# A change to a kernel

A Trainium2 kernel in raw Bass. Each change is traced through the code before it is run; then its result is given, and at the end why.

## The inputs

From the reference program:

~~~python
kernel_name = 'mk_xattn_ffn_d2_seqx_r4_27c215'
~~~

The reference program's inputs, by name, type and shape:

~~~text
x: float32 [16, 256, 256]
ctx_2048: float32 [16, 256, 512]
itok_Bx1_68_817: int32 [16, 1]
mask_BxS2_if0: int32 [16, 256]
L0_xattn_b: float32 [256]
L0_ffn_ln1_w: float32 [256]
L0_ffn_ln1_b: float32 [256]
L0_ffn_ln2_w: float32 [256]
L0_ffn_ln2_b: float32 [256]
L0_ffn_Wqkv: float32 [256, 768]
L0_ffn_bqkv: float32 [768]
L0_ffn_Wo: float32 [256, 256]
L0_ffn_bo: float32 [256]
L0_ffn_gate_W: float32 [256, 8]
L0_ffn_fc1_w: float32 [8, 1024, 256]
L0_ffn_fc1_b: float32 [8, 1024]
L0_ffn_fc2_w: float32 [8, 256, 1024]
L0_ffn_fc2_b: float32 [8, 256]
L1_xattn_W_in: float32 [256, 256]
L1_xattn_b_in: float32 [256]
L1_xattn_g_res: float32 [256]
L1_xattn_g_init: float32 [512]
L1_ffn_kernel: bfloat16 [256, 256]
L1_ffn_input_scale: float32 [1]
L1_ffn_kernel_scale: float32 [1]
L1_ffn_bias: bfloat16 [256]
~~~

## The kernel

This version passes the check below. Parts that the changes do not touch are left out, as marked.

~~~python
import math
from contextlib import ExitStack
import concourse.bass as bass
from concourse import mybir
F32 = mybir.dt.float32
BF16 = mybir.dt.bfloat16
I32 = mybir.dt.int32
U32 = mybir.dt.uint32
ALU = mybir.AluOpType
ACT = mybir.ActivationFunctionType
AX = mybir.AxisListType
P = 128
B, S, D = 16, 256, 256
DC = 512
H, DH = 16, 16
NT = B * S // P
QT = S // P
# ... lines 18 to 38 left out
        self.sem, self.names, self.n = sem, names.split(), len(names.split())
    def at(self, name, b):
        return b * self.n + self.names.index(name) + 1
class Turn:
# ... lines 43 to 45 left out
    def b(self, lag):
        return self.i - lag
    def on(self, lag):
        return self.loop or 0 <= self.i - lag < B
# ... lines 50 to 70 left out
def attention_phase(nc, io, keep, sem):
# ... lines 72 to 75 left out
    res, gap, place, base, cf, cb = (keep[n] for n in ("res", "gap", "place", "base", "cf", "cb"))
    xs = keep["xs"]
    rows, kext, any4, lncol = keep["rows"], keep["kext"], keep["any4"], keep["lncol"]
    with ExitStack() as ctx:
        def sb(name, shape, dt=F32):
            return ctx.enter_context(nc.sbuf_tensor(name, shape, dt))
        ctxb = sb("ctxb", [P, QT, DC])
# ... lines 83 to 117 left out
        tb = [ctx.enter_context(nc.psum_tensor(f"tb{n}", [P, 512], F32)) for n in range(2)]
        s1 = [ctx.enter_context(nc.psum_tensor(f"s1_{n}", [P, 2, S], F32)) for n in range(2)]
        s2 = [ctx.enter_context(nc.psum_tensor(f"s2_{n}", [P, 2, S], F32)) for n in range(2)]
        ob = ctx.enter_context(nc.psum_tensor("ob", [P, 4, S], F32))
# ... lines 122 to 146 left out
        def passed(eng, steps, name, t, lag, back=0):
            if t.ref - lag - back >= 0:
                eng.wait_ge(steps.sem, steps.at(name, t.b(lag) - back))
                if t.loop and (eng is nc.gpsimd or eng is nc.vector and name in ("stats", "stats2")):
                    eng.sem_inc(s_seen[eng.engine], 1)
# ... lines 152 to 173 left out
        def parity(b):
            return bass.ds(b % 2, 1)
        TOK = lambda t, lag: bass.ds(t.b(lag) * QT, QT)
        block = ctx.enter_context(nc.Block())
        n_load = 3
        @block.sync
        def _(sp):
            def load_ctx(t, lag):
                passed(sp, XD0, "stats", t, lag, 1)
                sp.dma_start(res[:, TOK(t, lag), :], io["x"][bass.ds(t.b(lag), 1)].rearrange("o (t p) d -> p (o t) d", p=P)).then_inc(s_x, 16)
                passed(sp, XD0, "klo", t, lag, 1)
                passed(sp, XP1, "v", t, lag, 1)
                sp.dma_start(ctxb[:], io["ctx"][bass.ds(t.b(lag), 1)].rearrange("o (t p) d -> p (o t) d", p=P)).then_inc(s_ctx, 16)
            load_ctx(Turn(0), 0)
            for dst, src in (
                (wqkv[:], io["wqkv"].rearrange("(k p) n -> p k n", p=P)),
                (wo[:], io["wo"].rearrange("(k p) n -> p k n", p=P)),
                (wgate[:], io["wgate"].rearrange("(k p) n -> p k n", p=P)),
            ):
                sp.dma_start(dst, src).then_inc(s_load, 16)
            load_ctx(Turn(1), 0)
            sp.wait_ge(s_set, 2)
            spare = NTILE - TOPK * B * S // SLOTS
            for n in range(spare):
                sp.dma_start(xs[E * REGION + n * SLOTS:E * REGION + (n + 1) * SLOTS, :].rearrange("(s p) d -> p s d", p=P),
                             empty[:].unsqueeze(1).broadcast_to((P, ST, D))).then_inc(s_empty, 16)
            with sp.Fori(2, B) as b:
                load_ctx(Turn(b, 2), 0)
            sp.wait_ge(s_empty, 16 * spare)
        @block.gpsimd
        def _(pool):
# ... lines 205 to 217 left out
            def x_norm(t, lag):
                r = rs["x"]
                passed(pool, XD0, "aggr", t, lag)
                pool.tensor_scalar(r[:, 0, :], mv["x"][:, :, 1], EPS, None, ALU.add).then_inc(XP0.sem, 1)
# ... lines 222 to 224 left out
                pool.tensor_tensor(r[:, 2, :], r[:, 1, :], any4[:, bass.ds(t.b(lag), 1)].broadcast_to((P, QT)), ALU.mult).then_inc(XP0.sem, 1)
# ... lines 226 to 233 left out
            def x_kext(t, lag):
                src = kext[:, bass.ds(t.b(lag), 1), :, :]
                for tt in range(QT):
                    last = pool.tensor_copy(ks["x"][:, tt, :, 48:52], src[:, :, tt, :].broadcast_to((P, H, 4)))
                last.then_inc(XP0.sem, 1)
            def x_v(t, lag):
# ... lines 240 to 242 left out
                pool.tensor_copy(v1["x"][:, :, :, 0:DH],
                                 ctxb[:, :, D:DC].rearrange("p t (h d) -> p t h d", h=H)).then_inc(XP1.sem, 1)
            def x_sum(t, lag):
                t_wait_read(pool, t, "x_back1", lag)
                pool.tensor_tensor(res[:, TOK(t, lag), :], res[:, TOK(t, lag), :], att["x"][:], ALU.add).then_inc(XP1.sem, 1)
            def c_norm(t, lag):
                r, v = rs["c"], mv["c"][:, :, 1]
                passed(pool, CD1, "aggr", t, lag)
                pool.tensor_scalar(r[:, 0, :], v, EPS, None, ALU.add).then_inc(CP1.sem, 1)
# ... lines 252 to 254 left out
                pool.tensor_tensor(r[:, 2, :], r[:, 1, :], r[:, 1, :], ALU.mult).then_inc(CP1.sem, 1)
                passed(pool, CP1, "r1sq", t, lag)
                pool.tensor_tensor(r[:, 3, :], r[:, 2, :], v, ALU.mult).then_inc(CP1.sem, 1)
                passed(pool, CP1, "v2", t, lag)
                pool.tensor_scalar(r[:, 4, :], r[:, 3, :], EPS, None, ALU.add).then_inc(CP1.sem, 1)
# ... lines 260 to 262 left out
                pool.tensor_tensor(r[:, 6, :], r[:, 5, :], r[:, 1, :], ALU.mult).then_inc(CP1.sem, 1)
            def c_norm2(t, lag):
                passed(pool, CD2, "aggr2", t, lag)
                pool.tensor_scalar(rs2[:, 0, :], mv2[:, :, 1], EPS, None, ALU.add).then_inc(CP2.sem, 1)
                passed(pool, CP2, "veps2", t, lag)
                pool.tensor_tensor(rs2[:, 1, :], rs2[:, 0, :], halfneg[:], ALU.pow).then_inc(CP2.sem, 1)
            def c_sum(t, lag):
                t_wait_read(pool, t, "c_wo", lag)
                pool.tensor_tensor(res[:, TOK(t, lag), :], res[:, TOK(t, lag), :], xp[:], ALU.add).then_inc(CP2.sem, 1)
            def r_scatter(t, lag):
                passed(pool, RD, "placeu", t, lag)
                for k in range(TOPK):
                    for tt in range(QT):
                        n = k * QT + tt
                        pool.indirect_dma_start(xs[:, :], bass.IndirectOffsetOnAxis(placeu[:, n:n + 1], 0), xh2[:, tt, :], None)\
                            .then_inc(s_rows, 16)
            def turn(t):
                if t.on(0):
                    x_v(t, 0)
                if t.on(1):
                    c_norm(t, 1)
                if t.on(3):
                    r_scatter(t, 3)
                if t.on(1):
                    split_copies("c", t, 1, "kq")
                if t.on(-1):
# ... lines 289 to 291 left out
                if t.on(2):
                    c_norm2(t, 2)
                    c_sum(t, 2)
                if t.on(0):
# ... lines 296 to 299 left out
        def _(act):
# ... lines 301 to 340 left out
            def c_xt(t, lag):
                t_wait_full(act, t, "c_xt", lag)
                src = tb[bank_of["c_xt"]][:].rearrange("p (k s) -> p k s", k=KD)
                for k in range(KD):
                    last = act.activation(nxt[:, k, :], src[:, k, :], ACT.Identity, scale=lncol[:, 0, k:k + 1], bias=lncol[:, 1, k:k + 1])
# ... lines 346 to 354 left out
            def turn(t):
                x, c1, c2, x_next = t.on(0), t.on(1), t.on(2), t.on(-1)
# ... lines 357 to 393 left out
        def _(v):
            v.wait_ge(s_set, 2)
            def stats(k, t, lag):
# ... lines 397 to 400 left out
                for tt in range(QT):
                    last = v.bn_stats(st[k][:, tt, :], res[:, bass.ds(t.b(lag) * QT + tt, 1), :].rearrange("p o d -> p (o d)"))
# ... lines 403 to 408 left out
            def x_q(t, lag):
                passed(v, XP0, "rq", t, lag)
                passed(v, XA0, "qhi", t, lag, 1)
                for tt in range(QT):
                    last = v.tensor_scalar(qf["x"][:, tt, :], res[:, bass.ds(t.b(lag) * QT + tt, 1), :], mv["x"][:, tt, 0:1],
                                           rs["x"][:, 2, tt:tt + 1], ALU.subtract, ALU.mult)
# ... lines 415 to 446 left out
            def normalize(k, t, lag, tiles):
                for qq in tiles:
# ... lines 449 to 455 left out
                    v.tensor_tensor(att[k][:, qq, :].rearrange("p (h d) -> p h d", h=H), view[:, :, 0:DH],
                                    rden[k][:, qq, :].unsqueeze(2).broadcast_to((P, H, DH)), ALU.mult).then_inc(t_free[bank_of[name]], 1)
# ... lines 458 to 461 left out
            def c_center(t, lag, dst, factor):
                if factor == 6:
                    passed(v, CP1, "r12", t, lag)
                for tt in range(QT):
                    last = v.tensor_scalar(dst[:, :, tt, :], res[:, bass.ds(t.b(lag) * QT + tt, 1), :], mv["c"][:, tt, 0:1],
                                           rs["c"][:, factor, tt:tt + 1], ALU.subtract, ALU.mult)
                last.then_inc(CD1.sem, 1)
            def c_nt(t, lag):
# ... lines 470 to 472 left out
                for k in range(KD):
                    last = v.tensor_scalar(n2[:, k, :], src[:, k, :], lncol[:, 2, k:k + 1], lncol[:, 3, k:k + 1], ALU.mult, ALU.add)
# ... lines 475 to 480 left out
            def c_xp(t, lag):
                t_wait_full(v, t, "c_wo", lag)
                passed(v, CP2, "x2", t, lag, 1)
                v.tensor_tensor(xp[:].rearrange("p t d -> p (t d)").unsqueeze(1), tb[bank_of["c_wo"]][:].unsqueeze(1),
                                xin[:, parity(t.b(lag))].rearrange("p o t d -> p o (t d)"), ALU.add).then_inc(t_free[bank_of["c_wo"]], 1)
# ... lines 486 to 495 left out
            def c_xh2(t, lag):
# ... lines 497 to 499 left out
                for tt in range(QT):
                    last = v.tensor_scalar(xh2[:, tt, :], xp[:, tt, :], mv2[:, tt, 0:1], rs2[:, 1, tt:tt + 1], ALU.subtract, ALU.mult)
                last.then_inc(CD2.sem, 1)
            def r_choose(t, lag, piece):
# ... lines 504 to 520 left out
                if piece == 3:
                    passed(v, RD, "idf", t, lag)
                    v.tensor_tensor(chosen[:].rearrange("p k t e -> p (k t) e"),
                                    cf[:, CF_IOTA:CF_IOTA + E].unsqueeze(1).broadcast_to((P, TOPK * QT, E)),
                                    idf[:].rearrange("p k t -> p (k t)").unsqueeze(2).broadcast_to((P, TOPK * QT, E)), ALU.is_equal).then_inc(RD.sem, 1)
                    passed(v, RD, "chosen", t, lag)
                    v.tensor_tensor(hot[:], chosen[:, 0], chosen[:, 1], ALU.add).then_inc(RD.sem, 1)
            def r_place(t, lag, piece):
                if piece == 0:
# ... lines 530 to 532 left out
                    v.tensor_tensor(rank[:], cnt[:, 0:QT, :], base[:].unsqueeze(1).broadcast_to((P, QT, E)), ALU.add).then_inc(RD.sem, 1)
                    passed(v, RD, "rank", t, lag)
                    v.tensor_tensor(base[:], cnt[:, QT, :], base[:], ALU.add).then_inc(t_free[bank_of["r_cnt"]], 1)
                    for k in range(TOPK):
                        last = v.tensor_tensor(picked[:, k], chosen[:, k], rank[:], ALU.mult)
                    last.then_inc(RD.sem, 1)
                if piece == 1:
                    passed(v, RD, "picked", t, lag)
                    v.tensor_reduce(placef[:], picked[:].rearrange("p k t e -> p (k t) e"), AX.X, ALU.add).then_inc(RD.sem, 1)
                if piece == 2:
# ... lines 543 to 545 left out
                    v.tensor_scalar(placeu[:], placef[:], -1.0, None, ALU.add).then_inc(RD.sem, 1)
                    v.tensor_scalar(place[:, bass.ds(t.b(lag), 1), :], placef[:].unsqueeze(1), -1.0, None, ALU.add).then_inc(RD.sem, 1)
            def turn(t):
                x, c1, c2, r, x_next = t.on(0), t.on(1), t.on(2), t.on(3), t.on(-1)
# ... lines 550 to 559 left out
                for n in range(STEPS):
# ... lines 561 to 564 left out
                    if c1 and n == 4:
                        c_center(t, 1, xh[:].unsqueeze(1), 6)
                    if r and 6 <= n < 9:
                        r_place(t, 3, n - 6)
                    if c1 and n == 10:
                        c_center(t, 1, xin[:, parity(t.b(1))], 1)
# ... lines 571 to 613 left out
        def _(pe):
# ... lines 615 to 757 left out
            def turn(t):
                x, c1, c2 = t.on(0), t.on(1), t.on(2)
# ... lines 760 to 767 left out
                for n in range(STEPS):
# ... lines 769 to 774 left out
                    if t.on(3) and n == 4:
# ... lines 776 to 826 left out
def setup_phase(nc, io, keep, sem):
    cf, cb, rows, res = keep["cf"], keep["cb"], keep["rows"], keep["res"]
    kext, any4, kq, bounds = keep["kext"], keep["any4"], keep["kq"], keep["bounds"]
    with ExitStack() as ctx:
        def sb(name, shape, dt=F32):
            return ctx.enter_context(nc.sbuf_tensor(name, shape, dt))
# ... lines 833 to 844 left out
        ginit = sb("ginit", [P, D])
        ends = ctx.enter_context(nc.psum_tensor("ends", [P, QT, B], F32))
# ... lines 847 to 849 left out
        loads = (
            (cf[:], io["cf"]), (cb[:], io["cb"]),
            (rows_f[:], io["rows"].rearrange("(p n) -> p n", p=P)), (seq_i[:], io["seq"].partition_broadcast(P)),
            (bcol[:], io["b"]),
            (scales[:, 0:1], io["s_in"].partition_broadcast(P)), (scales[:, 1:2], io["s_k"].partition_broadcast(P)),
            (kw[:], io["kern"].rearrange("(k p) n -> p k n", p=P)),
            (len_i[:], io["lens"]),
            (ginit[:], io["ginit"].partition_broadcast(P)),
            (keep["bias"][:], io["bias"].partition_broadcast(P)),
            (keep["lncol"][:], io["lncol"]),
        )
        block = ctx.enter_context(nc.Block())
        @block.sync
        def _(sp):
            for dst, src in loads:
                sp.dma_start(dst, src).then_inc(s_load, 16)
            sp.wait_ge(s_dve, 5)
            for part in range(3):
                sp.dma_start(rows_d[part].rearrange("(p n) -> p n", p=P), rows_m[:, part, :]).then_inc(s_parts, 16)
            sp.wait_ge(s_parts, 48)
            sp.dma_start(rows[:], rows_d[:, :]).then_inc(s_parts, 16)
            sp.wait_ge(s_parts, 64)
# ... lines 872 to 879 left out
        def _(v):
# ... lines 881 to 892 left out
            after(v.tensor_scalar(any4[:], seq_f[:], 0.0, DH ** -0.5, ALU.is_gt, ALU.mult))
# ... lines 894 to 899 left out
            for tt in range(QT):
                after(v.tensor_scalar(msk[:, tt, :], seq_f[:], cf[:, CF_ROW + tt:CF_ROW + tt + 1], NEG_BIG, ALU.is_le, ALU.mult))
                for part in range(3):
                    after(v.tensor_scalar(kext[:, :, tt, part], any_f[:], bpf[:, part, tt:tt + 1], None, ALU.mult))
                after(v.tensor_tensor(kext[:, :, tt, 3], msk[:, tt, :], any_f[:], ALU.mult))
            after(v.tensor_copy(keep["base"][:], cf[:, CF_REG:CF_REG + E]))
            after(v.reciprocal(rscale[:], scales[:]))
            after(v.tensor_copy(keep["r_in"][:], rscale[:, 0:1]))
            after(v.tensor_tensor(keep["s_out"][:], scales[:, 0:1], scales[:, 1:2], ALU.mult))
            after(v.tensor_scalar(kwf[:], kw[:], rscale[:, 1:2], None, ALU.mult))
            after(v.tensor_single_scalar(kexp[:].bitcast(I32), kwf[:].bitcast(I32), 0x7F800000, op=ALU.bitwise_and))
            after(v.tensor_scalar(kbig[:], kexp[:], 2.0 ** -6, C20, ALU.max, ALU.mult))
            after(v.tensor_tensor(ksum[:], kwf[:], kbig[:], ALU.add))
            after(v.tensor_tensor(kq[:], ksum[:], kbig[:], ALU.subtract))
            after(v.tensor_scalar(keep["ginit"][:], ginit[:], math.exp(-PATCH_EPS), None, ALU.mult))
            v.wait_ge(s_ends, 1)
            after(v.tensor_scalar(bounds[:, 0], ends[:], -1.0, None, ALU.add))
            after(v.tensor_scalar(bounds[:, 1], ends[:], -1.0 + S, None, ALU.add))
def expert_phase(nc, io, keep, sem):
    cf, cb, rows, lncol, base, xs, ys = (keep[n] for n in ("cf", "cb", "rows", "lncol", "base", "xs", "ys"))
# ... lines 920 to 924 left out
    with ExitStack() as ctx:
        def sb(name, shape, dt=F32):
            return ctx.enter_context(nc.sbuf_tensor(name, shape, dt))
# ... lines 928 to 945 left out
        pt = ctx.enter_context(nc.psum_tensor("pt", [P, KD, SLOTS], F32))
        hb = [ctx.enter_context(nc.psum_tensor(f"hb{n}", [P, 512], F32)) for n in range(NH)]
        yb = [ctx.enter_context(nc.psum_tensor(f"yb{n}", [P, 512], F32)) for n in range(ST)]
# ... lines 949 to 955 left out
        block = ctx.enter_context(nc.Block())
# ... lines 957 to 968 left out
        def rows_of(a, r, n):
            return a[bass.ds(r, n), :].rearrange("(s p) d -> p s d", p=P)
        def weight_parts(e):
            one, rows_each = bass.ds(e, 1), CHUNK // D
            parts = [(io["fc1"][one, k * P:(k + 1) * P, :].rearrange("o p f -> p (o f)"), [w[:, one, k, :] for w in w1]) for k in range(KD)]
            for n in range(0, FT, rows_each):
                parts.append((io["fc2"][one, n * P:(n + rows_each) * P, :].rearrange("o (k p) d -> p (o k) d", p=P),
# ... lines 976 to 980 left out
        def pad(eng, experts):
            eng.wait_ge(s_zero, 1)
            eng.wait_ge(s_tab, FILLED)
            for e in experts:
                r = eng.value_load(pad_u[0:1, e:e + 1], min_val=e * REGION, max_val=e * REGION + B * S)
                eng.dma_start(rows_of(xs, r, SLOTS), zeros[:].unsqueeze(1).broadcast_to((P, ST, D))).then_inc(s_padded, 16)
        @block.sync
        def _(sp):
            for n, (src, _) in enumerate(weight_parts(0)):
                sp.dma_start(as_part(first[n], n), src).then_inc(s_first[n], 16)
            sp.dma_start(b1[:], io["fc1b"]).then_inc(s_b1, 16)
            pad(sp, range(0, E // 2))
            sp.wait_ge(s_padded, 16 * E)
            sp.wait_ge(s_tab, TABLE)
            def load_x(j, n, h):
                r = sp.value_load(row_u[0:1, bass.ds(j, 1)], min_val=0, max_val=NROWS - SLOTS)
                wait(sp, s_t, j - 1)
                sp.dma_start(xt[n][:], rows_of(xs, r, SLOTS)).then_inc(s_xt[n], 16)
            tiles_loop(sp, load_x)
            for n in range(2):
                sp.wait_ge(s_out[n], 16 * ((NTILE + 1 - n) // 2))
        @block.gpsimd
        def _(pool):
            pool.memset(zeros[:], 0.0).then_inc(s_zero, 1)
            def split_weights(e):
                for n, (src, (high, low)) in enumerate(weight_parts(e)):
                    done = e * (2 * PARTS) + 2 * n
                    got = as_part(wf[:], n).unsqueeze(1)
# ... lines 1009 to 1021 left out
        def _(act):
            act.activation(eg[:], keep["gap"][:], ACT.Exp).then_inc(s_eg, 1)
            pad(act, range(E // 2, E))
            for n, (_, (high, _)) in enumerate(weight_parts(0)):
                act.wait_ge(s_first[n], 16)
                act.activation(high, as_part(first[n], n).unsqueeze(1), ACT.Copy).then_inc(s_high0, 1)
# ... lines 1028 to 1034 left out
            def body(j, n, h):
                e = act.value_load(ex7[0:1, bass.ds(j, 1)], min_val=0, max_val=E - 1)
                for f in range(FT):
                    act.wait_ge(s_h, j * FT + f + 1)
                    wait(act, s_lo, j * FT + f + 1 - NH)
                    act.activation(hf[:, f % NH, :], hb[f % NH][:, 0:SLOTS], ACT.Gelu, bias=b1[:, bass.ds(e * FT + f, 1)]).then_inc(s_gelu, 1)
# ... lines 1041 to 1050 left out
        def _(v):
# ... lines 1052 to 1059 left out
            after(v.tensor_scalar(tiles_i[:], fill[:], float(SLOTS - 1), None, ALU.add))
            after(v.tensor_single_scalar(tiles_i[:], tiles_i[:], SLOTS.bit_length() - 1, op=ALU.arith_shift_right))
            after(v.tensor_copy(tiles[:], tiles_i[:]))
            after(v.tensor_tensor_scan(ends[:], one8[:], tiles[:], 0.0, ALU.mult, ALU.add))
            after(v.tensor_copy(starts[:, 0:1], cf[:, CF_REG:CF_REG + 1]))
            after(v.scalar_tensor_tensor(out=starts[:, 1:E + 1], in0=ends[:], scalar=-float(SLOTS), in1=cf[:, CF_REG + 1:CF_REG + E + 1],
                                         op0=ALU.mult, op1=ALU.add))
            number = cf[0:1, CF_IOTA:CF_IOTA + NTILE]
            after(v.tensor_tensor(ended, number.unsqueeze(2).broadcast_to((1, NTILE, E)),
                                  ends[0:1, :].unsqueeze(1).broadcast_to((1, NTILE, E)), ALU.is_ge))
            after(v.tensor_reduce(ex[:], ended, AX.X, ALU.add))
            after(v.tensor_tensor(is_ex[:], cf[0:1, CF_IOTA:CF_IOTA + E + 1].unsqueeze(1).broadcast_to((1, NTILE, E + 1)),
                                  ex[:].unsqueeze(2).broadcast_to((1, NTILE, E + 1)), ALU.is_equal))
            after(v.tensor_tensor(is_ex[:], is_ex[:], starts[0:1, :].unsqueeze(1).broadcast_to((1, NTILE, E + 1)), ALU.mult))
            after(v.tensor_reduce(row[:], is_ex[:], AX.X, ALU.add))
            after(v.scalar_tensor_tensor(out=row[:], in0=number, scalar=float(SLOTS), in1=row[:], op0=ALU.mult, op1=ALU.add))
# ... lines 1076 to 1078 left out
            for n, (_, (high, low)) in enumerate(weight_parts(0)):
                v.wait_ge(s_high0, n + 1)
                v.wait_ge(s_first[n], 16)
                v.tensor_tensor(low, as_part(first[n], n).unsqueeze(1), high, ALU.subtract).then_inc(s_split, 2)
            def weigh(j):
                v.wait_ge(s_t, j + 1)
                for k in range(KD):
                    last = v.tensor_scalar(nf[:, k, :], pt[:, k, :], lncol[:, 2, k:k + 1], lncol[:, 3, k:k + 1], ALU.mult, ALU.add)
# ... lines 1087 to 1103 left out
            after(v.tensor_scalar(den[:], eg[:], 1.0, None, ALU.add))
            after(v.reciprocal(keep["g1"][:], den[:]))
            after(v.tensor_tensor(keep["g2"][:], eg[:], keep["g1"][:], ALU.mult))
            place = keep["place"][:].rearrange("p b n -> p (b n)")
            after(v.tensor_scalar(shift[:], tiles[:], float(SLOTS), -float(REGION), ALU.mult, ALU.add))
            after(v.tensor_copy(moved, place))
            for e in range(1, E):
                after(v.tensor_scalar(move, place, float(e * REGION), shift[:, e - 1:e], ALU.is_ge, ALU.mult))
                after(v.tensor_tensor(moved, moved, move, ALU.add))
            after(v.tensor_copy(keep["place_y"][:].rearrange("p b n -> p (b n)"), moved))
        @block.tensor
        def _(pe):
            ones3, idf = cb[0:3, CB_ONE:CB_ONE + P], cf[:, CF_ID:CF_ID + P]
            def turn_tile(j, n, h):
                pe.wait_ge(s_xt[n], h * 16 + 16)
                wait(pe, s_nf, j)
                for k in range(KD):
                    for s in range(ST):
                        last = pe.transpose(pt[:, k, s * P:(s + 1) * P], xt[n][:, s, k * P:(k + 1) * P], idf)
                last.then_inc(s_t, 1)
            pe.wait_ge(s_tab, TABLE)
            def body(j, n, h):
                e = pe.value_load(ex7[0:1, bass.ds(j, 1)], min_val=0, max_val=E - 1)
                one = bass.ds(e, 1)
                pe.wait_ge(s_split, (e + 1) * (2 * PARTS))
                pe.sem_inc(s_seen_pe, 1)
                pe.wait_ge(s_nl, j + 1)
                for f in range(FT):
                    wait(pe, s_gelu, j * FT + f + 1 - NH)
                    i = 0
                    for k in range(KD):
                        for wp, xp in ((0, 0), (0, 1), (1, 0)):
                            last = pe.matmul(hb[f % NH][:, 0:SLOTS], w1[wp][:, one, k, f * P:(f + 1) * P].rearrange("p o f -> p (o f)"),
                                             nx[xp][:, k, :], start=i == 0, stop=i == 3 * KD - 1)
                            i += 1
                    last.then_inc(s_h, 1)
                if not isinstance(j, int) or j + 1 < NTILE:
                    turn_tile(j + 1, 1 - n, h + n)
                for k in range(ST):
                    wait(pe, s_yt, (j - 1) * ST + k + 1)
                    out = yb[k][:, 0:D]
                    pe.sem_inc(s_seen_pe, 1)
                    pe.matmul(out, ones3, rows[:, bass.ds(e * D + RW_FC2, D)], start=True, stop=False)
                    for f in range(FT):
                        if k == 0:
                            pe.wait_ge(s_lo, j * FT + f + 1)
                        for hp, wp in ((0, 0), (0, 1), (1, 0)):
                            last = pe.matmul(out, hid[hp][:, f, k * P:(k + 1) * P],
                                             w2[wp][:, one, f, :].rearrange("p o d -> p (o d)"), start=False, stop=f == FT - 1 and hp == 1)
                    last.then_inc(s_y, 1)
            turn_tile(0, 0, 0)
            tiles_loop(pe, body)
def last_phase(nc, io, keep, sem):
    res, cf, cb, rows, bounds, kq, lncol = (keep[n] for n in ("res", "cf", "cb", "rows", "bounds", "kq", "lncol"))
    with ExitStack() as ctx:
        def sb(name, shape, dt=F32):
            return ctx.enter_context(nc.sbuf_tensor(name, shape, dt))
        win = sb("win", [P, KD, D])
        where = sb("where", [P, TOPK * QT], U32)
# ... lines 1163 to 1169 stand in the diff
        bnd, cum, plug = sb("bnd", [P, S]), sb("cum", [P, S]), sb("plug", [P, S])
        take = sb("take", [P, QT, S])
        mt = sb("mt", [P, QT, S])
        sth, mvh, rh = sb("sth", [P, QT, 6]), sb("mvh", [P, QT, 2]), sb("rh", [P, 7, QT])
        xh, nt = sb("xh_c", [P, QT, D]), sb("nt", [P, KD, S])
        x3 = sb("x3", [P, 2, QT, D])
        stq, mvq, rq = sb("stq", [P, QT, 6]), sb("mvq", [P, QT, 2]), sb("rq", [P, 2, QT])
        xb = sb("xb", [P, QT, D], BF16)
        qv, qe, qb, qsum = (sb(n, [P, QT, D]) for n in ("qv", "qe", "qb", "qsum"))
        qq = sb("qq", [P, QT, D], BF16)
        qt = sb("qt", [P, KD, S], BF16)
        y, ybias = sb("y", [P, QT, D], BF16), sb("ybias", [P, QT, D], BF16)
        out = sb("out_t", [P, QT, D])
        p_cnt, p_mt, p_t, p_h, p_q, p_y = (ctx.enter_context(nc.psum_tensor(n, [P, 512], F32)) for n in ("p_cnt", "p_mt", "p_t", "p_h", "p_q", "p_y"))
        s_load, s_cx, s_set, s_out = sem("l_load"), sem("l_ctx"), sem("l_set"), sem("l_out")
        s_seen = {e.engine: sem(f"l_seen_{n}") for e, n in ((nc.gpsimd, "pool"), (nc.vector, "dve"))}
        AD = Steps(sem("a_dve"), "eq bound bnd cum plug take u")
        AP_ = Steps(sem("a_pool"), "ms rms")
        AA = Steps(sem("a_act"), "square mt")
        AE = Steps(sem("a_pe"), "cnt mt")
        SD = Steps(sem("s_dve"), "sum1 sum2 stats aggr")
        HD = Steps(sem("h_dve"), "xh x3")
        HA = Steps(sem("h_act"), "nt")
        GP = Steps(sem("g_pool"), "where")
        s_yg = sem("rows_gathered")
        HP = Steps(sem("s_pool"), "veps r1 r1sq v2 v2eps r2 r12")
        HE = Steps(sem("h_pe"), "t h")
        QD = Steps(sem("q_dve"), "stats aggr xb exp big sum q bias")
        QP = Steps(sem("q_pool"), "veps rstd out")
        QA = Steps(sem("q_act"), "v qt y")
        QE = Steps(sem("q_pe"), "t y")
        def passed(eng, steps, name, t, lag, back=0):
            if t.ref - lag - back >= 0:
                eng.wait_ge(steps.sem, steps.at(name, t.b(lag) - back))
                if t.loop and (eng is nc.gpsimd or eng is nc.vector and name in ("stats", "sum2", "xh")):
                    eng.sem_inc(s_seen[eng.engine], 1)
        def parity(b):
            return bass.ds(b % 2, 1)
        block = ctx.enter_context(nc.Block())
        @block.sync
        def _(sp):
# ... lines 1211 to 1218 stand in the diff
            run_turns(sp, turn, lambda t: None)
            sp.wait_ge(s_out, 16 * B)
        @block.gpsimd
        def _(pool):
            pool.memset(halfneg[:], -0.5)
            pool.memset(ones[:], 1.0).then_inc(s_set, 1)
            pool.wait_ge(s_set, 1)
            def gather(t, lag):
                if t.ref - lag >= 1:
                    pool.wait_ge(s_yg, t.b(lag) * (16 * TOPK * QT))
                    pool.sem_inc(s_seen[pool.engine], 1)
                pool.tensor_copy(where[:].unsqueeze(1), keep["place_y"][:, bass.ds(t.b(lag), 1), :]).then_inc(GP.sem, 1)
                passed(pool, GP, "where", t, lag)
                passed(pool, SD, "sum2", t, lag, 1)
                for k in range(TOPK):
                    for tt in range(QT):
                        n = k * QT + tt
                        pool.indirect_dma_start(yg[:, k, tt, :], None, keep["ys"][:, :], bass.IndirectOffsetOnAxis(where[:, n:n + 1], 0))\
                            .then_inc(s_yg, 16)
            def turn(t):
                if t.on(3):
                    passed(pool, QD, "bias", t, 3)
                    if t.ref - 3 >= 1:
                        pool.wait_ge(s_out, t.b(3) * 16)
                    pool.tensor_tensor(out[:].unsqueeze(1), x3[:, parity(t.b(3))], ybias[:].unsqueeze(1), ALU.add).then_inc(QP.sem, 1)
                if t.on(2):
                    passed(pool, QD, "aggr", t, 2)
# ... lines 1246 to 1258 stand in the diff
                    pool.tensor_scalar(rh[:, 0, :], v, EPS, None, ALU.add).then_inc(HP.sem, 1)
                    passed(pool, HP, "veps", t, 0)
                    pool.tensor_tensor(rh[:, 1, :], rh[:, 0, :], halfneg[:], ALU.pow).then_inc(HP.sem, 1)
                    passed(pool, HP, "r1", t, 0)
                    pool.tensor_tensor(rh[:, 2, :], rh[:, 1, :], rh[:, 1, :], ALU.mult).then_inc(HP.sem, 1)
                    passed(pool, HP, "r1sq", t, 0)
                    pool.tensor_tensor(rh[:, 3, :], rh[:, 2, :], v, ALU.mult).then_inc(HP.sem, 1)
                    passed(pool, HP, "v2", t, 0)
                    pool.tensor_scalar(rh[:, 4, :], rh[:, 3, :], EPS, None, ALU.add).then_inc(HP.sem, 1)
                    passed(pool, HP, "v2eps", t, 0)
                    pool.tensor_tensor(rh[:, 5, :], rh[:, 4, :], halfneg[:], ALU.pow).then_inc(HP.sem, 1)
                    passed(pool, HP, "r2", t, 0)
                    passed(pool, HD, "xh", t, 1)
                    pool.tensor_tensor(rh[:, 6, :], rh[:, 5, :], rh[:, 1, :], ALU.mult).then_inc(HP.sem, 1)
            run_turns(pool, turn, lambda t: gather(t, 0))
# ... lines 1274 to 1279 stand in the diff
                    passed(act, HE, "h", t, 1, 1)
# ... lines 1281 to 1292 stand in the diff
                if t.on(2):
                    passed(act, QE, "t", t, 2)
                    act.activation(qt[:].rearrange("p k s -> p (k s)"), p_q[:].bitcast(BF16)[:, 0:2 * S], ACT.Copy).then_inc(QA.sem, 1)
                if t.on(0):
                    passed(act, AE, "mt", t, 0)
                    passed(act, HE, "h", t, 0, 1)
                    act.activation(mt[:].rearrange("p t s -> p (t s)"), p_mt[:], ACT.Copy).then_inc(AA.sem, 1)
                if t.on(2):
                    passed(act, QE, "y", t, 2)
                    passed(act, QD, "bias", t, 2, 1)
                    act.activation(y[:].rearrange("p t d -> p (t d)"), p_y[:], ACT.Copy, scale=keep["s_out"][:, 0:1]).then_inc(QA.sem, 1)
            run_turns(act, turn, lambda t: None)
        @block.vector
        def _(v):
# ... lines 1307 to 1316 stand in the diff
                    passed(v, HE, "t", t, 1, 1)
                    for tt in range(QT):
                        last = v.tensor_scalar(xh[:, tt, :].unsqueeze(1), tok[tt], mvh[:, tt, 0:1], rh[:, 6, tt:tt + 1], ALU.subtract, ALU.mult)
                    last.then_inc(HD.sem, 1)
                if a:
                    iota = cf[:, CF_IOTA:CF_IOTA + S]
                    where = lambda side, tt: bounds[:, side, tt, bass.ds(t.b(0), 1)]
                    passed(v, AE, "cnt", t, 0, 1)
# ... lines 1325 to 1330 stand in the diff
                    for tt in range(QT):
                        last = v.bn_stats(stq[:, tt, :], x3q[:, :, tt, :].rearrange("p o d -> p (o d)"))
                    last.then_inc(QD.sem, 1)
                if a:
                    passed(v, AD, "eq", t, 0)
                    for tt in range(QT):
                        last = v.scalar_tensor_tensor(out=bnd_in[:, tt, :], in0=iota, scalar=where(1, tt), in1=eq[:, tt, :],
                                                      op0=ALU.is_equal, op1=ALU.add)
                    last.then_inc(AD.sem, 1)
                if q:
                    passed(v, QD, "stats", t, 2)
                    for tt in range(QT):
                        last = v.bn_aggr(mvq[:, tt, :], stq[:, tt, :])
                    last.then_inc(QD.sem, 1)
                if a:
                    here = [res[:, bass.ds(t.b(0) * QT + tt, 1), :] for tt in range(QT)]
                    def add_rows(k, g):
                        for tt in range(QT):
                            last = v.scalar_tensor_tensor(out=here[tt], in0=yg[:, k, tt, :].unsqueeze(1), scalar=g[:, bass.ds(t.b(0) * QT + tt, 1)],
                                                          in1=here[tt], op0=ALU.mult, op1=ALU.add)
                        last.then_inc(SD.sem, 1)
                    v.wait_ge(s_yg, (t.b(0) + 1) * (16 * TOPK * QT))
                    add_rows(0, keep["g1"])
                    passed(v, AE, "cnt", t, 0)
                    v.tensor_scalar(bnd[:], p_cnt[:, 0:S], 1.0, None, ALU.min).then_inc(AD.sem, 1)
                    passed(v, SD, "sum1", t, 0)
                    add_rows(1, keep["g2"])
                    passed(v, AD, "bnd", t, 0)
                    v.tensor_tensor_scan(cum[:], ones[:], bnd[:], 0.0, ALU.mult, ALU.add).then_inc(AD.sem, 1)
                    passed(v, SD, "sum2", t, 0)
                    for tt in range(QT):
                        last = v.bn_stats(sth[:, tt, :], here[tt].rearrange("p o d -> p (o d)"))
                    last.then_inc(SD.sem, 1)
                    passed(v, AD, "cum", t, 0)
                    v.tensor_scalar(plug[:], cum[:], -1.0, 0.0, ALU.add, ALU.max).then_inc(AD.sem, 1)
                if q:
                    passed(v, QP, "rstd", t, 2)
                    for tt in range(QT):
                        last = v.tensor_scalar(xb[:, tt, :].unsqueeze(1), x3q[:, :, tt, :], mvq[:, tt, 0:1], rq[:, 1, tt:tt + 1], ALU.subtract, ALU.mult)
                    last.then_inc(QD.sem, 1)
                if a:
                    passed(v, SD, "stats", t, 0)
                    passed(v, HD, "xh", t, 1)
                    for tt in range(QT):
                        last = v.bn_aggr(mvh[:, tt, :], sth[:, tt, :])
                    last.then_inc(SD.sem, 1)
                    passed(v, AD, "plug", t, 0)
                    passed(v, AE, "mt", t, 0, 1)
# ... lines 1379 to 1384 stand in the diff
                    passed(v, QD, "exp", t, 2)
                    v.tensor_scalar(qb[:], qe[:], 2.0 ** -6, C20, ALU.max, ALU.mult).then_inc(QD.sem, 1)
                    passed(v, QD, "big", t, 2)
                    v.tensor_tensor(qsum[:], qv[:], qb[:], ALU.add).then_inc(QD.sem, 1)
# ... lines 1389 to 1401 stand in the diff
                    v.tensor_tensor(x3[:, parity(t.b(1))].rearrange("p o t d -> p o (t d)"),
                                    p_h[:].unsqueeze(1),
                                    res[:, bass.ds(t.b(1) * QT, QT), :].rearrange("p t d -> p (t d)").unsqueeze(1), ALU.add).then_inc(HD.sem, 1)
            run_turns(v, turn, lambda t: None)
        @block.tensor
        def _(pe):
            idb, idf = cb[:, CB_ID:CB_ID + P], cf[:, CF_ID:CF_ID + P]
            ones3, onesb = cb[0:3, CB_ONE:CB_ONE + P], cb[:, CB_ONE:CB_ONE + P]
            pe.wait_ge(s_load, 16)
            def turn(t):
                a, h, q = t.on(0), t.on(1), t.on(2)
                if h:
                    passed(pe, HD, "xh", t, 1)
                    passed(pe, HA, "nt", t, 1, 1)
                    for k in range(KD):
                        for tt in range(QT):
                            last = pe.transpose(p_t[:, k * S + tt * P:k * S + (tt + 1) * P], xh[:, tt, k * P:(k + 1) * P], idf)
                    last.then_inc(HE.sem, 1)
                if a:
                    passed(pe, AD, "bound", t, 0)
                    passed(pe, AD, "bnd", t, 0, 1)
                    for tt in range(QT):
                        last = pe.matmul(p_cnt[:, 0:S], onesb, bnd_in[:, tt, :], start=tt == 0, stop=tt == QT - 1)
                    last.then_inc(AE.sem, 1)
                if h:
                    passed(pe, HA, "nt", t, 1)
                    passed(pe, AA, "mt", t, 1)
                    passed(pe, AD, "u", t, 1)
                    passed(pe, HD, "x3", t, 1, 1)
                    half = parity(t.b(1))
                    for tt in range(QT):
                        o = p_h[:, tt * D:(tt + 1) * D]
                        ts_ = slice(tt * P, (tt + 1) * P)
                        pe.matmul(o, ones3, rows[:, RW_IN:RW_IN + D], start=True, stop=False)
                        for k in range(KD):
                            pe.matmul(o, nt[:, k, ts_], win[:, k, :], start=False, stop=False)
                        for k in range(QT):
                            last = pe.matmul(o, mt[:, k, ts_], u[:, half, k, :].rearrange("p o d -> p (o d)"),
                                             start=False, stop=k == QT - 1)
                    last.then_inc(HE.sem, 1)
                if q:
                    passed(pe, QD, "q", t, 2)
                    passed(pe, QA, "qt", t, 2, 1)
                    pq = p_q[:].bitcast(BF16)
                    for k in range(KD):
# ... lines 1447 to 1449 left out
                if a:
                    passed(pe, AD, "take", t, 0)
                    passed(pe, AA, "mt", t, 0, 1)
# ... lines 1453 to 1456 left out
                if q:
                    passed(pe, QA, "qt", t, 2)
                    passed(pe, QA, "y", t, 2, 1)
# ... lines 1460 to 1464 left out
def build(nc, io):
    with ExitStack() as ctx:
        def sb(name, shape, dt=F32):
            return ctx.enter_context(nc.sbuf_tensor(name, shape, dt))
        def sem(name):
            return ctx.enter_context(nc.semaphore(name))
        keep = {
# ... lines 1472 to 1474 left out
            "xs": nc.dram_tensor("xs", (NROWS, D), F32, kind="Internal").ap(),
            "ys": nc.dram_tensor("ys", (NTILE * SLOTS, D), F32, kind="Internal").ap(),
# ... lines 1477 to 1479 left out
            "bias": sb("bias", [P, D], BF16), "lncol": sb("lncol", [P, 5, KD]),
            "r_in": sb("r_in", [P, 1]), "s_out": sb("s_out", [P, 1]), "ginit": sb("ginit_s", [P, D]),
        }
        setup_phase(nc, io, keep, sem)
        attention_phase(nc, io, keep, sem)
        expert_phase(nc, io, keep, sem)
        last_phase(nc, io, keep, sem)
# ... lines 1487 to 1508 left out
def kernel(**inputs):
# ... lines 1510 to 1515 left out
    data = {
        "cf": cf, "cb": cb, "x": a["x"], "ctx": a["ctx_2048"], "seq": a["itok_Bx1_68_817"].reshape(-1),
# ... lines 1518 to 1521 left out
        "win": a["L1_xattn_W_in"].T, "ginit": a["L1_xattn_g_init"][0:D],
        "kern": a["L1_ffn_kernel"], "s_in": a["L1_ffn_input_scale"], "s_k": a["L1_ffn_kernel_scale"], "bias": a["L1_ffn_bias"],
# ... lines 1524 to 1526 left out
    io = {k: nc.dram_tensor(f"in_{k}", v.shape, mybir.dt.from_np(v.dtype), kind="ExternalInput").ap() for k, v in data.items()}
    io["out"] = nc.dram_tensor("out", (B, S, D), F32, kind="ExternalOutput").ap()
    build(nc, io)
    r = run(nc, [{f"in_{k}": v for k, v in data.items()}], core_ids=[0])
    return r.results[0]["out"]
~~~

## The check

Each version is built for the chip and then run in the instruction-level simulator with its race detector on. The run must end, and the outputs must be finite and agree with the reference within bounds. A version can fail by a data race, a semaphore race, a deadlock, NaN or inf, wrong values, a read of memory that it has not written, or a refusal by the build. The simulator fills memory that was never written with NaN and refuses most reads of bytes that still belong to an earlier tile.

## Change 1, to the kernel above

~~~diff
--- before.py
+++ after.py
@@ -1163,7 +1163,7 @@
         yg = sb("yg", [P, TOPK, QT, D])
         ones = sb("ones", [P, S])
         halfneg = sb("halfneg_c", [P, QT])
-        cx, junk = sb("cx", [P, QT, DC]), sb("junk", [P, QT, DC])
+        cx, junk = sb("cx", [P, 2, QT, DC]), sb("junk", [P, QT, DC])
         ss, ra = sb("ss", [P, QT]), sb("ra", [P, 2, QT])
         u = sb("u", [P, 2, QT, D])
         eq, bnd_in = sb("eq", [P, QT, S]), sb("bnd_in", [P, QT, S], BF16)
@@ -1211,8 +1211,9 @@
             sp.dma_start(win[:], io["win"].rearrange("(k p) n -> p k n", p=P)).then_inc(s_load, 16)
             def turn(t):
                 if t.on(0):
-                    passed(sp, AD, "u", t, 0, 1)
-                    sp.dma_start(cx[:], io["ctx"][bass.ds(t.b(0), 1)].rearrange("o (t p) d -> p (o t) d", p=P)).then_inc(s_cx, 16)
+                    passed(sp, AD, "u", t, 0, 2)
+                    passed(sp, AA, "square", t, 0, 1)
+                    sp.dma_start(cx[:, parity(t.b(0))], io["ctx"][bass.ds(t.b(0), 1)].rearrange("o (t p) d -> p o t d", p=P)).then_inc(s_cx, 16)
                 if t.on(3):
                     passed(sp, QP, "out", t, 3)
                     sp.dma_start(io["out"][bass.ds(t.b(3), 1)].rearrange("o (t p) d -> p (o t) d", p=P), out[:]).then_inc(s_out, 16)
@@ -1246,13 +1247,14 @@
                     pool.tensor_scalar(rq[:, 0, :], mvq[:, :, 1], EPS, None, ALU.add).then_inc(QP.sem, 1)
                     passed(pool, QP, "veps", t, 2)
                     pool.tensor_tensor(rq[:, 1, :], rq[:, 0, :], halfneg[:], ALU.pow).then_inc(QP.sem, 1)
-                if t.on(-1):
-                    gather(t, -1)
                 if t.on(0):
                     passed(pool, AA, "square", t, 0)
                     pool.tensor_scalar(ra[:, 0, :], ss[:], 1.0 / DC, EPS, ALU.mult, ALU.add).then_inc(AP_.sem, 1)
                     passed(pool, AP_, "ms", t, 0)
+                    passed(pool, AD, "u", t, 0, 1)
                     pool.tensor_tensor(ra[:, 1, :], ra[:, 0, :], halfneg[:], ALU.pow).then_inc(AP_.sem, 1)
+                if t.on(-1):
+                    gather(t, -1)
                 if t.on(0):
                     v = mvh[:, :, 1]
                     passed(pool, SD, "aggr", t, 0)
@@ -1274,6 +1276,12 @@
         @block.scalar
         def _(act):
             def turn(t):
+                if t.on(0):
+                    act.wait_ge(s_cx, (t.b(0) + 1) * 16)
+                    passed(act, AP_, "ms", t, 0, 1)
+                    for tt in range(QT):
+                        last = act.activation(junk[:, tt, :].unsqueeze(1), cx[:, parity(t.b(0)), tt, :], ACT.Square, accum_out=ss[:, tt:tt + 1])
+                    last.then_inc(AA.sem, 1)
                 if t.on(1):
                     passed(act, HE, "t", t, 1)
                     pt = p_t[:].rearrange("p (k s) -> p k s", k=KD)
@@ -1281,12 +1289,6 @@
                     for k in range(KD):
                         last = act.activation(nt[:, k, :], pt[:, k, :], ACT.Copy, scale=lncol[:, 4, k:k + 1])
                     last.then_inc(HA.sem, 1)
-                if t.on(0):
-                    act.wait_ge(s_cx, (t.b(0) + 1) * 16)
-                    passed(act, AP_, "ms", t, 0, 1)
-                    for tt in range(QT):
-                        last = act.activation(junk[:, tt, :], cx[:, tt, :], ACT.Square, accum_out=ss[:, tt:tt + 1])
-                    last.then_inc(AA.sem, 1)
                 if t.on(2):
                     passed(act, QD, "xb", t, 2)
                     act.activation(qv[:], xb[:], ACT.Copy, scale=keep["r_in"][:, 0:1]).then_inc(QA.sem, 1)
@@ -1307,10 +1309,6 @@
             v.wait_ge(s_set, 1)
             def turn(t):
                 a, h, q = t.on(0), t.on(1), t.on(2)
-                if t.on(3):
-                    passed(v, QA, "y", t, 3)
-                    passed(v, QP, "out", t, 3, 1)
-                    v.tensor_tensor(ybias[:], y[:], keep["bias"][:].unsqueeze(1).broadcast_to((P, QT, D)), ALU.add).then_inc(QD.sem, 1)
                 if h:
                     tok = [res[:, bass.ds(t.b(1) * QT + tt, 1), :] for tt in range(QT)]
                     passed(v, HP, "r12", t, 1)
@@ -1325,6 +1323,10 @@
                     for tt in range(QT):
                         last = v.tensor_scalar(eq[:, tt, :], iota, where(0, tt), None, ALU.is_equal)
                     last.then_inc(AD.sem, 1)
+                if t.on(3):
+                    passed(v, QA, "y", t, 3)
+                    passed(v, QP, "out", t, 3, 1)
+                    v.tensor_tensor(ybias[:], y[:], keep["bias"][:].unsqueeze(1).broadcast_to((P, QT, D)), ALU.add).then_inc(QD.sem, 1)
                 if q:
                     x3q = x3[:, parity(t.b(2))]
                     passed(v, HD, "x3", t, 2)
@@ -1379,6 +1381,13 @@
                     for tt in range(QT):
                         last = v.tensor_scalar(take[:, tt, :], plug[:], cf[:, CF_ROW + tt:CF_ROW + tt + 1], None, ALU.is_equal)
                     last.then_inc(AD.sem, 1)
+                if a:
+                    passed(v, AP_, "rms", t, 0)
+                    passed(v, HE, "h", t, 0, 2)
+                    for tt in range(QT):
+                        last = v.scalar_tensor_tensor(out=u[:, parity(t.b(0)), tt, :].rearrange("p o d -> p (o d)"), in0=cx[:, parity(t.b(0)), tt, 0:D].rearrange("p o d -> p (o d)"),
+                                                      scalar=ra[:, 1, tt:tt + 1], in1=keep["ginit"][:], op0=ALU.mult, op1=ALU.mult)
+                    last.then_inc(AD.sem, 1)
                 if q:
                     passed(v, QA, "v", t, 2)
                     v.tensor_single_scalar(qe[:].bitcast(I32), qv[:].bitcast(I32), 0x7F800000, op=ALU.bitwise_and).then_inc(QD.sem, 1)
@@ -1389,13 +1398,6 @@
                     passed(v, QD, "sum", t, 2)
                     passed(v, QE, "t", t, 2, 1)
                     v.tensor_tensor(qq[:], qsum[:], qb[:], ALU.subtract).then_inc(QD.sem, 1)
-                if a:
-                    passed(v, AP_, "rms", t, 0)
-                    passed(v, HE, "h", t, 0, 2)
-                    for tt in range(QT):
-                        last = v.scalar_tensor_tensor(out=u[:, parity(t.b(0)), tt, :].rearrange("p o d -> p (o d)"), in0=cx[:, tt, 0:D],
-                                                      scalar=ra[:, 1, tt:tt + 1], in1=keep["ginit"][:], op0=ALU.mult, op1=ALU.mult)
-                    last.then_inc(AD.sem, 1)
                 if h:
                     passed(v, HE, "h", t, 1)
                     passed(v, QP, "out", t, 1, 2)
~~~

### Trace

1. Hunks in order.
 - `cx` becomes `[P, 2, QT, DC]`: 8192 bytes per partition instead of 4096.
 - The sync queue's `cx` load goes to `cx[:, parity(b)]`; its waits become "u" of b-2 and "square" of b-1.
 - Pool: the `ra` block moves ahead of `gather(t, -1)`, with a new wait on "u" of b-1 before the `pow`.
 - Act: the Square block moves to the head of the turn and uses the parity half.
 - DVE: `ybias` moves from the head of the turn to after `eq`. The `u` block moves ahead of exp/big/sum/q and reads the parity half.

2. Do the step numbers still match the issue order? AD is "eq bound bnd cum plug take u", so u(b) = 7b+7, and `u` still follows `take`. QD has bias(b) = 8b+8. In turn n, bias(n-3) precedes stats(n-2), since the new place is before `x3q`. AA issues square(n), then mt(n). AP_ keeps ms, rms. All values match.

3. Load into `cx`.
 - b=0 and b=1 have no "u" wait; b=1 waits AA >= 1, square(0).
 - b=2 waits AD >= 7 (u(0)) and AA >= 3 (square(1)). Half 0 was last read by square(0) and u(0). ScalarE is strict FIFO, so square(1) complete means square(0) is done.
 - b=15 waits u(13) and square(14), and overwrites half 1, used by b=13.

 The loop has `t.on(3)` live, so its first turn is at least 3 and back=2 is never skipped there.

4. Can two loads feed `s_cx` at once? The Trainium skill's DMA page warns that two in flight on one semaphore can fill each other's count. Load b is issued only after square(b-1), which itself waited `(t.b(0) + 1) * 16` = 16b, so load b-1 had landed. Only one is ever in flight.

5. Waits once inherited from the load's "u" of b-1.
 - `ra[:, 1]` is read by u(b-1). The new `passed(pool, AD, "u", t, 0, 1)` stands before its overwrite.
 - `ss` is read by ms(b-1), and Act waits for exactly that.
 - `ra[:, 0]` is read by pow(b-1) and overwritten by ms(b), which stands before the new wait. Is that read finished? Between them Pool waits on later instructions of its own, such as `passed(pool, HP, "r2", t, 0)` in turn b-1. All Q7 cores must have finished that later instruction, and each serves its share in order, so pow(b-1) is over. This holds from b=1 too.
 - `u[:, parity]` keeps `passed(v, HE, "h", t, 0, 2)`.

6. `pow` reads `ra[:, 0]` after the "ms" wait; the "u" wait between them only delays it. The Pool waits in loops also bump `s_seen`, by the unchanged helper. No printed line waits on that semaphore.

7. Cycle check, turn n.
 - Sync load(n) needs u(n-2) and square(n-1).
 - Act square(n) needs load(n), ms(n-1) and Act's turn n-1. That turn's y(n-3) comes from PE turn n-1 and needs bias(n-4) from DVE turn n-1.
 - Pool's out(n-3) needs bias(n-3), which DVE gives after eq(n) and cnt(n-1).
 - Pool rms(n) needs square(n) and u(n-1), then gather(n+1) needs sum2(n). DVE reaches sum2(n) with gather(n), issued in Pool turn n-1.
 - DVE u(n) needs rms(n) and h(n-2).
 - xb(n-2) needs rstd(n-2), ahead of ms in Pool.
 - PE h(n-1) needs nt, mt, u of n-1 and x3(n-2).

 Nothing points forward. In turn 0, square(0), ms, rms and gather(1) follow with sum2(0) reachable, because gather(0) came from the prologue. In turn 15 `t.on(-1)` is off, and turns 16 to 18 skip the `a` parts.

8. `gather` after its move: `where` is rewritten only after `s_yg >= 64b` (TOPK 2), and `yg` only after sum2(b-1). `ybias`: y(b) waits bias(b-1), and bias waits out(b-4) in turn b. Both orders survive.

9. Operands. The load's destination and source are both [P,1,QT,DC]. Square has `junk[...].unsqueeze(1)` and cx, both [P,1,512], with `accum_out` [P,1]. `u` reads [P,1,256] merged to [P,256], the merge its output already used. One SBUF input of fp32, one of `ginit`, both start at partition 0, so no quadrant mismatch. Parity halves agree: b%2 in load, Square and `u`.

10. Space: +4 KiB. The printed tiles of this phase come near 60 KiB, beside `res` at 32 KiB; most other `keep` sizes are left out, so no full total can be formed. No sign of pressure shows.

11. The displaced DVE q chain keeps each wait ("v", "exp", "big", "sum", QE "t"). `u` touches none of its tiles.

12. The riskiest access is the overwrite of `ra` once the load runs ahead; the new "u" wait before `pow`, together with the HP waits for `ra[:, 0]`, closes it. No fault stands, so the forecast is a pass; the residue is in the left-out `run_turns` and sizes.

Verdict before the run: it passes the check (chance of passing: 86 in 100).

### Result

The version passed the check.

## Why change 1 passed

A near version failed with a data race:

~~~text
RaceCondition: Single-core race (core 0)
WRITE(ra) without proper synchronization with prior op READ(ra) which is DVE instruction #2419, but this WRITE is only synchronized with DVE instructions through #2418.
Prior Instruction I-11126 : DVE TensorScalarPtr wait:S[a_pool]>=2 out=[dt.float32@u_set:[[1024, 128], [1, 256]]] in=[dt.float32@cx_set:[[2048, 128], [1, 256]], dt.float32@ra_set+2:[[4, 128], [1, 1]], dt.float32@ginit_s_set:[[256, 128], [1, 256]]] op0=AluOpType.mult reverse0=False op1=AluOpType.mult reverse1=False apply_transpose=False is_tensor_scalar_addr=False is_scalar_tensor_tensor=True is_tensor_tensor_scan=False negate_second_output=False 
[cut]
~~~

From that version to this one:

~~~diff
--- before.py
+++ after.py
@@ -1252,4 +1252,5 @@
                     pool.tensor_scalar(ra[:, 0, :], ss[:], 1.0 / DC, EPS, ALU.mult, ALU.add).then_inc(AP_.sem, 1)
                     passed(pool, AP_, "ms", t, 0)
+                    passed(pool, AD, "u", t, 0, 1)
                     pool.tensor_tensor(ra[:, 1, :], ra[:, 0, :], halfneg[:], ALU.pow).then_inc(AP_.sem, 1)
                 if t.on(-1):
~~~

The place most easily broken is `ra[:, 1]`. The old load waited `passed(sp, AD, "u", t, 0, 1)`. Square waited for that load and ms for square, so the `pow` of batch b came after `u` of batch b-1 had read its scalar. With two `cx` halves the load waits for `u` of b-2 and "square" of b-1, and that chain no longer covers the read. `ra` itself still has one copy.

The line that keeps it right is `passed(pool, AD, "u", t, 0, 1)`, placed before the `pow`; for batch 1 it waits for the seventh AD increment, u(0).

The near version lacks only that line. Its message names a READ(ra) by a DVE TensorScalarPtr with `wait:S[a_pool]>=2`, output in the first half of `u`, and scalar at `ra_set+2`, which is `ra[:, 1, 0]`. AP_ value 2 is rms(0), so this is u(0). The writer is cut from the message; it is likely the `pow` of batch 1.

The rule comes from the message: a write to `ra` must be synchronized with the earlier DVE read. `ra[:, 0]` needs no new wait: Pool has since waited on its own later `r2` increment. `cx` is covered by "u" of b-2 and "square" of b-1. Behaviour on the chip is not run.

The trace in hindsight. The forecast was right. Step 5 decided it: it listed what the load's former wait on `u` of b-1 had protected, and closed the overwrite of `ra[:, 1]` with the new Pool wait. The near run confirms that this wait is needed. Recounted: u(b) is 7b+7, bias(b) is 8b+8, the gather wait is 64b, and `cx` grows from 4096 to 8192 bytes per partition. The pass settles the doubts on space and on deadlock for the simulated build. Step 3's first loop turn rested on the left-out `run_turns`, and step 10's total on left-out `keep` shapes.

To carry over. When a buffer is doubled and its load's wait loosened from one turn back to two, list every single-copy tile that the old wait protected through the chain, here `ra`, and check that each overwrite is still synchronized with the last reader.
